# A change to a kernel

A Trainium2 kernel in raw Bass. Each change is traced through the code before it is run; then its result is given, and at the end why.

## The kernel

This version passes the check below. Parts that the changes do not touch are left out, as marked.

~~~python
from contextlib import ExitStack
import concourse.bass as bass
from concourse import mybir
F32 = mybir.dt.float32
I32 = mybir.dt.int32
ALU = mybir.AluOpType
ACT = mybir.ActivationFunctionType
AX = mybir.AxisListType
P = 128
SLOTS = 8
PAIRS = SLOTS // 2
MASKED = -1.0e9
ABSENT = -3.0e9
DEPTH = 4
MIN_CHUNKS = DEPTH + 1
PAD_KEY = 0.25
def build(nc, a, out):
    B, L = a["history"].shape
    LAST = a["hist_W"].shape[0] - 1
    D = a["hist_W"].shape[1]
    G = B // P
    MAXC = L // SLOTS
    T = G * MAXC + DEPTH
    LAST_KEY = -(LAST + 1.0)
    DUMMY = 2
    NK = (G * MAXC + MAXC) * SLOTS
    NU, NI = a["user_W"].shape[0], a["item_W"].shape[0]
    NC_, DC = a["cat_W"].shape
    ND, DD = a["dur_W"].shape
    H1, H2 = a["aW1"].shape
    FU, FI = a["user_dense"].shape[1], a["item_dense"].shape[1]
    M0, M1 = a["mW1"].shape
    X_USER, X_ITEM, X_UD = 0, D, 2 * D
    M_CAT, M_UD = 2 * D, 2 * D + DC + DD
    X_ID = X_UD + FU
    X_POOL = X_ID + FI
    XW = X_POOL + D
    XB = XW - P
    NV = -(-NC_ // P)
    KC = NC_ // NV
    CD = 32
    BF16 = mybir.dt.bfloat16
    N = PAIRS * P
    AW = D + 1
# ... lines 45 to 47 left out
    with ctx:
        def sb(name, shape, dt=F32):
            return ctx.enter_context(nc.sbuf_tensor(name, shape, dt))
        def psum(name, shape):
            return ctx.enter_context(nc.psum_tensor(name, shape, F32))
        def sem(name):
            return ctx.enter_context(nc.semaphore(name))
        hist_nat = sb("hist_nat", [P, G, L], I32)
        hist_ids = sb("hist_ids", [P, G + 1, L], I32)
        raw_ids = sb("raw_ids", [P, 4, G], I32)
        row_nat = sb("row_nat", [P, 4, G])
        rank_rows = sb("rank_rows", [P, 4, G])
        row_ids = sb("row_ids", [P, 4, G], I32)
        starts = sb("starts", [G, T])
        before_slots = sb("before_slots", [G, 1])
        end_slot = sb("end_slot", [G, 1])
        in_group = sb("in_group", [G, T])
# ... lines 65 to 73 left out
        ranked_i = sb("ranked_i", [P, G], I32)
        count_i = sb("count_i", [P, G], I32)
        rank_count = sb("rank_count", [P, G])
        place_i = sb("place_i", [P, G], I32)
        hist_row = sb("hist_row", [P, G], I32)
        is_at = sb("is_at", [P, G, G])
        picked = sb("picked", [P, 4, G, G])
        dense_nat = sb("dense_nat", [P, G, FU + FI])
        dense_pick = sb("dense_pick", [P, FU + FI, G])
        probs_pick = sb("probs_pick", [P, G, G])
        probs_nat = sb("probs_nat", [P, G])
        wrap_ids = sb("wrap_ids", [P, 4, G])
        scratch = sb("scratch", [P, max(G * L, 2 * G * P)])
        in_range = scratch[:, 0:G * L].rearrange("p (g l) -> p g l", g=G)
        wide = scratch[:, 0:2 * G * P].rearrange("p (k b) -> p k b", k=2)
# ... lines 89 to 100 left out
        rows_all = sb("rows_all", [P, NK], I32)
        vals_all = sb("vals_all", [P, NK])
# ... lines 103 to 112 left out
        hist_in = sb("hist_in", [P, DEPTH, SLOTS, D])
        hist_pe = sb("hist_pe", [P, SLOTS * D])
        rows_x = sb("rows_x", [P, 2, SLOTS + 1, AW])
# ... lines 116 to 125 left out
        x_all = sb("x_all", [P, G + 1, XW])
# ... lines 127 to 157 left out
        mw_cd = sb("mw_cd", [3 * CD, M0])
        mw0 = sb("mw0", [P, 2, M0])
# ... lines 160 to 172 left out
        ids_loaded = sem("ids_loaded")
# ... lines 174 to 179 left out
        hist0_gathered = sem("hist0_gathered")
        hist_gathered = sem("hist_gathered")
        consts_loaded = sem("consts_loaded")
        weights_loaded = sem("weights_loaded")
        dense_loaded = sem("dense_loaded")
        zeroed = sem("zeroed")
        pool_zeroed = sem("pool_zeroed")
        ids_ready = sem("ids_ready")
        emb_gathered = sem("emb_gathered")
        side_gathered = sem("side_gathered")
        setup_dve = sem("setup_dve")
        setup_pe = sem("setup_pe")
        bias_read = sem("bias_read")
        item_turned = sem("item_turned")
        item_kept = sem("item_kept")
        item_low = sem("item_low")
# ... lines 196 to 199 left out
        last_l3 = sem("last_l3")
        tables_loaded = sem("tables_loaded")
        mlp_loaded = sem("mlp_loaded")
        ids_wide = sem("ids_wide")
        wide_kept = sem("wide_kept")
        hot_ready = sem("hot_ready")
        dense_step = sem("dense_step")
        plan_ready = sem("plan_ready")
        w_ready = sem("w_ready")
        sorted_ = sem("sorted_")
        sorting = sem("sorting")
        sort_chain = sem("sort_chain")
        prep_step = sem("prep_step")
# ... lines 213 to 242 left out
        stored = sem("stored")
        def grouped(ap):
            return ap.rearrange("(p g) f -> p g f", g=G)
        def load_chunks(eng, g):
            return eng.value_load(plan[0:1, bass.ds(g, 1)], min_val=MIN_CHUNKS, max_val=MAXC)
        def load_before(eng, g):
            return eng.value_load(plan[0:1, bass.ds(g + 32, 1)], min_val=0, max_val=G * MAXC)
        turned = (psT, psX, psM0, psM1)
        last_ps = (psL1, psY)
        block = ctx.enter_context(nc.Block())
        N_CONST, N_WEIGHT, N_DENSE, N_TABLE, N_MLP = 4, 22, 2, 3, 12
        @block.sync
        def _(sp):
            for k in range(4):
                part = slice(k * (G // 4), (k + 1) * (G // 4))
                sp.dma_start(hist_nat[:, part, :], grouped(a["history"])[:, part, :]).then_inc(hist_loaded[k], 16)
            sp.dma_start(lanes[:, :], a["lanes"]).then_inc(consts_loaded, 16)
            sp.dma_start(ident[:, :], a["ident"]).then_inc(consts_loaded, 16)
            sp.dma_start(scan[:, :], a["scan"]).then_inc(consts_loaded, 16)
            sp.dma_start(starts[:, :], a["starts"]).then_inc(consts_loaded, 16)
            sp.dma_start(vocab[:, :], a["vocab"]).then_inc(tables_loaded, 16)
            sp.dma_start(dense_nat[:, :, 0:FU], grouped(a["user_dense"])).then_inc(dense_loaded, 16)
            sp.dma_start(dense_nat[:, :, FU:FU + FI], grouped(a["item_dense"])).then_inc(dense_loaded, 16)
            sp.wait_ge(slots_ready, 3)
            total = sp.value_load(plan[0:1, 32 + G:33 + G], min_val=G * MIN_CHUNKS, max_val=G * MAXC)
            rounds = sp.snap((total + (DEPTH - 1)) // DEPTH)
            for p in range(DEPTH):
                sp.wait_ge(sorted_, p + 1)
                sp.dma_start(idx[p][:, :], rows_all[:, p * SLOTS:(p + 1) * SLOTS]).then_inc(idx_loaded[p], 16)
            with sp.Fori(0, rounds) as i:
                for p in range(DEPTH):
                    count = sp.value_load(gathers_to[0:1, bass.ds(i * DEPTH + p, 1)], min_val=1, max_val=T * SLOTS)
                    sp.wait_ge(gathered[p], count * 16)
                    sp.sem_inc(landed, 1)
                    sp.wait_ge(sorted_, i * DEPTH + (DEPTH + 1 + p))
                    sp.dma_start(idx[p][:, :],
                                 rows_all[:, bass.ds(i * (DEPTH * SLOTS) + (DEPTH + p) * SLOTS, SLOTS)]
                                 ).then_inc(idx_loaded[p], 16)
            sp.sem_inc(landed, 1)
            last = sp.snap(rounds * 16 + 16)
            for p in range(DEPTH):
                sp.wait_ge(idx_loaded[p], last)
            sp.wait_ge(probs_ready, 2)
            sp.dma_start(out.rearrange("(p g) -> p g", g=G), probs_nat[:, :]).then_inc(stored, 16)
            sp.wait_ge(stored, 16)
        @block.gpsimd
        def _(pool):
            def rows(table, ids, dst):
                return pool.indirect_dma_start(
                    out=dst, out_offset=None, in_=table, in_offset=bass.IndirectOffsetOnAxis(ap=ids, axis=0))
            def slot_row(p, j):
                rows(a["hist_W"], idx[p][:, j:j + 1], hist_in[:, p, j, :]).then_inc(gathered[p], 16)
            pool.memset(vals_all[:, :], LAST_KEY)
            pool.memset(rows_x[:, :, :, :], 1.0)
            pool.memset(hist_in[:, :, :, :], 0.0)
            pool.memset(rows_all[:, :], LAST)
            pool.memset(hist_ids[:, G, :], LAST).then_inc(pool_zeroed, 1)
            pool.wait_ge(pool_zeroed, 1)
            pool.wait_ge(ranks_ready, 1)
            EARLY = 4
            def history(g):
                rows(a["history"], hist_row[:, g:g + 1], hist_ids[:, g, :]
                     ).then_inc(hist_gathered if g else hist0_gathered, 16)
            for g in range(EARLY):
                history(g)
            pool.wait_ge(ids_ready, 1)
            for g in range(G):
                rows(a["item_W"], row_ids[:, 1, g:g + 1], x_all[:, g + 1, X_ITEM:X_ITEM + D]).then_inc(emb_gathered, 16)
            for g in range(EARLY, G):
                history(g)
            for g in range(G):
                rows(a["user_W"], row_ids[:, 0, g:g + 1], x_all[:, g + 1, X_USER:X_USER + D]).then_inc(side_gathered, 16)
            pool.wait_ge(plan_ready, 1)
            pool.wait_ge(zeroed, 1)
            pool.wait_ge(slots_ready, 2)
            total = pool.value_load(plan[0:1, 32 + G:33 + G], min_val=G * MIN_CHUNKS, max_val=G * MAXC)
            with pool.Fori(0, pool.snap((total + (DEPTH - 1)) // DEPTH)) as i:
                for p in range(DEPTH):
                    pool.wait_ge(idx_loaded[p], (i + 1) * 16)
                    pool.wait_ge(copied, i * (2 * DEPTH) + (2 * p + 2))
                    pool.sem_inc(begun, 1)
                    used = pool.value_load(slots_of[0:1, bass.ds(i * DEPTH + p, 1)], min_val=1, max_val=SLOTS)
                    slot_row(p, 0)
                    with pool.If(used > SLOTS - 1):
                        for j in range(1, SLOTS):
                            slot_row(p, j)
                    with pool.Else():
                        for j in range(1, SLOTS - 1):
                            with pool.If(used > j):
                                slot_row(p, j)
        @block.scalar
        def _(act):
            wt = a["aW0"]
            Wh, Wt, Wp, Wd = (wt[k * D:(k + 1) * D, :] for k in range(4))
            for k, name in enumerate(("user_id", "item_id", "item_category", "item_dur_bkt")):
                act.dma_start(raw_ids[:, k, :], a[name].rearrange("(p g) -> p g", g=G)).then_inc(ids_loaded, 16)
            act.wait_ge(zeroed, 1)
            n = 0
            def load(dst, src):
                act.dma_start(dst, src).then_inc(weights_loaded, 16)
                return 1
            for h in range(2):
# ... lines 345 to 358 left out
            n += load(last_col[:, :], a["hist_W"][LAST:LAST + 1, :].rearrange("o f -> f o"))
            n += load(last_row[:, 0:D], a["hist_W"][LAST:LAST + 1, :].broadcast_to([P, D]))
            assert n == N_WEIGHT + 4
            act.dma_start(tab[0:KC, 0:NV, 0:DC], a["cat_W"].rearrange("(k p) f -> p k f", p=KC)
                          ).then_inc(tables_loaded, 16)
            act.dma_start(tab[0:ND, NV, DC:DC + DD], a["dur_W"]).then_inc(tables_loaded, 16)
            mlp_loads = [(mw_cd[k * CD:k * CD + DC + DD, :], a["mW0"][M_CAT:M_UD, :]) for k in range(3)]
            mlp_loads += [(mw0[:, 0, :], a["mW0"][0:P, :]), (mw0[0:XB, 1, :], a["mW0"][M_UD:M_UD + XB, :])]
            for h in range(2):
                mlp_loads += [(mw1[:, h, :], a["mW1"][h * P:(h + 1) * P, :]),
                              (mb0[:, h:h + 1], a["mb0"][h * P:(h + 1) * P].rearrange("(f o) -> f o", o=1))]
            mlp_loads += [(mw2[:, :], a["mW2"]), (mb1[:, :], a["mb1"].rearrange("(f o) -> f o", o=1)),
                          (mb2[:, :], a["mb2"].rearrange("(o f) -> o f", o=1).broadcast_to([P, 1]))]
            for dst, src in mlp_loads:
                act.dma_start(dst, src).then_inc(mlp_loaded, 16)
# ... lines 374 to 378 left out
            def keep_wide(r):
                act.wait_ge(ids_wide, r + 1)
                act.activation(wide[:, 0, r * N:(r + 1) * N], psL1[:, :], ACT.Copy)
                act.activation(wide[:, 1, r * N:(r + 1) * N], psL2[:, :], ACT.Copy).then_inc(wide_kept, 1)
# ... lines 383 to 400 left out
            keep_wide(2)
            keep_wide(3)
            act.wait_ge(mlp_loaded, 16 * N_MLP)
            def mlp_parts(slot, g1):
                def rows():
                    act.wait_ge(x_ready, g1)
                    act.wait_ge(dense_step, slot * 2 + 1)
                    act.activation(x_pe[:, :], x_all[:, slot, :] if isinstance(slot, int)
                                   else x_all[:, bass.ds(slot, 1), :].rearrange("p o f -> p (o f)"),
                                   ACT.Copy).then_inc(x_copied, 1)
                def transposed_rows():
                    act.wait_ge(xT_done, g1)
                    act.activation(xT[:, 0:P], psX[:, 0:P], ACT.Copy)
                    act.activation(xT[0:XB, P:2 * P], psX[0:XB, P:2 * P], ACT.Copy)
                    act.activation(cd_T[:, :], psX[0:3 * CD, 2 * P:3 * P], ACT.Copy).then_inc(xT_ready, 1)
                def layer0():
                    act.wait_ge(m0_done, g1)
                    act.activation(m0[:, 0:P], psM0[:, 0:P], ACT.Relu, bias=mb0[:, 0:1])
                    act.activation(m0[:, P:2 * P], psM0[:, P:2 * P], ACT.Relu, bias=mb0[:, 1:2]
                                   ).then_inc(m0_ready, 1)
                def layer1():
                    act.wait_ge(m1_done, g1)
                    act.activation(m1[:, :], psM1[:, 0:P], ACT.Relu, bias=mb1[:, :]).then_inc(m1_ready, 1)
                def logit():
                    act.wait_ge(y_done, g1)
                    dst = logits[:, slot:slot + 1] if isinstance(slot, int) else logits[:, bass.ds(slot, 1)]
                    act.activation(dst, psY[:, 0:1], ACT.Copy).then_inc(y_read, 1)
                return rows, transposed_rows, layer0, layer1, logit
            none = [lambda: None] * 5
            act.sem_inc(weighted, 1)
            act.wait_ge(side_gathered, 16 * G)
            act.wait_ge(pool_zeroed, 1)
            def rows_of(at):
                if isinstance(at, int):
                    return hist_in[:, at, :, :]
                return hist_in[:, bass.ds(at, 1), :, :].rearrange("p o j d -> p (o j) d")
            def copy_hist(at):
                act.activation(hist_pe[:, :].rearrange("p (j d) -> p j d", d=D), rows_of(at), ACT.Copy
                               ).then_inc(copied, 1)
            def copy_rows(at, half):
                dst = rows_x[:, half, 0:SLOTS, 0:D] if isinstance(half, int) else \
                    rows_x[:, bass.ds(half, 1), 0:SLOTS, 0:D].rearrange("p o j d -> p (o j) d")
                act.activation(dst, rows_of(at), ACT.Copy).then_inc(copied, 1)
# ... lines 444 to 484 left out
        def _(pe):
            pe.wait_ge(consts_loaded, 16 * N_CONST)
            pe.wait_ge(counts_ready, 1)
            pe.transpose(psX[0:G, 0:P], rank_count[:, :], ident[:, :]).then_inc(setup_pe, 1)
# ... lines 489 to 498 left out
            def widen(r):
                if r:
                    pe.wait_ge(wide_kept, r)
                for q in range(4):
                    g = 4 * r + q
                    pe.matmul(psL1[:, q * P:(q + 1) * P], rank_rows[:, 2, g:g + 1].broadcast_to([P, P]), ident[:, :],
                              start=True, stop=True)
                    ins = pe.matmul(psL2[:, q * P:(q + 1) * P], rank_rows[:, 3, g:g + 1].broadcast_to([P, P]),
                                    ident[:, :], start=True, stop=True)
                ins.then_inc(ids_wide, 1)
            pe.wait_ge(ids_ready, 1)
            widen(0)
            widen(1)
# ... lines 512 to 542 left out
            widen(3)
            pe.wait_ge(mlp_loaded, 16 * N_MLP)
            pe.wait_ge(wide_kept, G // 4)
            def transpose_rows():
                for q in range(PAIRS):
                    ins = pe.transpose(psT[:, q * P:(q + 1) * P], hist_pe[:, q * P:(q + 1) * P], ident[:, :])
                ins.then_inc(transposed, 1)
            def mlp_parts(slot, g1):
                def rows():
                    pe.wait_ge(x_copied, g1)
                    pe.transpose(psX[:, 0:P], x_pe[:, 0:P], ident[:, :])
                    pe.transpose(psX[0:XB, P:2 * P], x_pe[:, P:XW], ident[:, :])
                    pe.wait_ge(hot_ready, slot + 1)
                    for k in range(NV + 1):
                        rows = KC if k < NV else ND
                        ins = pe.matmul(psX[0:3 * CD, 2 * P:3 * P], tab_parts[0:rows, k, :], hot[0:rows, k, :],
                                        start=(k == 0), stop=(k == NV))
                    ins.then_inc(xT_done, 1)
                def layer0():
                    pe.wait_ge(xT_ready, g1)
                    for h in range(2):
                        pe.matmul(psM0[:, h * P:(h + 1) * P], mw0[:, 0, h * P:(h + 1) * P], xT[:, 0:P],
                                  start=True, stop=False)
                        pe.matmul(psM0[:, h * P:(h + 1) * P], mw0[0:XB, 1, h * P:(h + 1) * P],
                                  xT[0:XB, P:2 * P], start=False, stop=False)
                        ins = pe.matmul(psM0[:, h * P:(h + 1) * P], mw_cd[:, h * P:(h + 1) * P],
                                        cd_T[:, :], start=False, stop=True)
                    ins.then_inc(m0_done, 1)
                def layer1():
                    pe.wait_ge(m0_ready, g1)
                    for h in range(2):
                        ins = pe.matmul(psM1[:, 0:P], mw1[:, h, :], m0[:, h * P:(h + 1) * P],
                                        start=(h == 0), stop=(h == 1))
                    ins.then_inc(m1_done, 1)
                def logit():
                    pe.wait_ge(m1_ready, g1)
                    pe.matmul(psY[:, 0:1], m1[:, :], mw2[:, :], start=True, stop=True).then_inc(y_done, 1)
                return rows, layer0, layer1, logit
            none = [lambda: None] * 4
            def chunk(t, item, mlp=none):
# ... lines 583 to 589 left out
                rows()
                pe.wait_ge(copied, t * 2 + (2 * DEPTH + 3))
                transpose_rows()
                pe.wait_ge(h1_ready, t + 1)
# ... lines 594 to 607 left out
            pe.wait_ge(plan_ready, 1)
            pe.wait_ge(copied, 2 * DEPTH + 1)
            transpose_rows()
            with pe.Fori(0, G) as g:
# ... lines 612 to 621 left out
        def _(dve):
            step = [0]
            def chain(ins):
                step[0] += 1
                ins.then_inc(setup_dve, 1)
                dve.wait_ge(setup_dve, step[0])
# ... lines 628 to 634 left out
            dve.memset(tab[:, :, :], 0.0)
            dve.memset(last_row[:, D:AW], 1.0)
            dve.memset(logits[:, :], 0.0)
            dve.memset(plan[:, :], DUMMY)
            dve.memset(last_score[:, G:G + 1], 0.0).then_inc(zeroed, 1)
            dve.wait_ge(zeroed, 1)
            for k in range(4):
                part = slice(k * (G // 4), (k + 1) * (G // 4))
                dve.wait_ge(hist_loaded[k], 16)
                chain(dve.tensor_scalar(in_range[:, part, :], hist_nat[:, part, :], float(LAST), None, ALU.is_lt))
                ins = dve.tensor_reduce(row_count[:, part], in_range[:, part, :], AX.X, ALU.add)
            chain(ins)
            dve.wait_ge(consts_loaded, 16 * N_CONST)
            chain(dve.scalar_tensor_tensor(out=rank_key[:, :], in0=row_count[:, :], scalar=float(G),
                                           in1=lanes[:, 0:G], op0=ALU.mult, op1=ALU.add))
# ... lines 650 to 652 left out
            chain(dve.tensor_copy(ranked_i[:, :], ranked[:, :]))
            dve.tensor_scalar(count_i[:, :], ranked_i[:, :], G.bit_length() - 1, None, ALU.logical_shift_right)
            chain(dve.tensor_scalar(place_i[:, :], ranked_i[:, :], G - 1, None, ALU.bitwise_and))
            dve.tensor_copy(rank_count[:, :], count_i[:, :]).then_inc(counts_ready, 1)
            dve.tensor_scalar(hist_row[:, :], place_i[:, :], lanes[:, G:G + 1], None, ALU.add
                              ).then_inc(ranks_ready, 1)
            dve.wait_ge(ids_loaded, 64)
            sizes = (NU, NI, NC_, ND)
            for k in range(4):
                ins = dve.tensor_scalar(wrap_ids[:, k, :], raw_ids[:, k, :], 0.0, float(sizes[k]), ALU.is_lt, ALU.mult)
            chain(ins)
            chain(dve.tensor_tensor(wrap_ids[:, :, :], wrap_ids[:, :, :], raw_ids[:, :, :], ALU.add))
            for k in range(4):
                ins = dve.tensor_scalar(row_nat[:, k, :], wrap_ids[:, k, :], 0.0, float(sizes[k] - 1), ALU.max, ALU.min)
            chain(ins)
            chain(dve.tensor_tensor(
                is_at[:, :, :], ranked[:, :].rearrange("p (r o) -> p r o", o=1).broadcast_to([P, G, G]),
                rank_key[:, :].rearrange("p (o g) -> p o g", o=1).broadcast_to([P, G, G]), ALU.is_equal))
            for k in range(4):
                ins = dve.tensor_tensor(
                    picked[:, k, :, :], is_at[:, :, :],
                    row_nat[:, k, :].rearrange("p (o g) -> p o g", o=1).broadcast_to([P, G, G]), ALU.mult)
            chain(ins)
            chain(dve.tensor_reduce(rank_rows[:, :, :], picked[:, :, :, :], AX.X, ALU.add))
            dve.tensor_copy(row_ids[:, :, :], rank_rows[:, :, :]).then_inc(ids_ready, 1)
            dve.wait_ge(setup_pe, 1)
            chain(dve.tensor_reduce(max_col[:, :], psX[0:G, 0:P], AX.X, ALU.max))
            chain(dve.tensor_scalar(chunks_i[:, :], max_col[:, :], float(SLOTS - 1), None, ALU.add))
            chain(dve.tensor_scalar(chunks_i2[:, :], chunks_i[:, :], SLOTS.bit_length() - 1, None,
                                    ALU.logical_shift_right))
            dve.tensor_scalar(chunks_f[:, :], chunks_i2[:, :], float(MIN_CHUNKS), None, ALU.max
# ... lines 684 to 692 left out
            chain(dve.tensor_scalar(in_group[:, :], in_group[:, :], 0.0, float(SLOTS), ALU.max, ALU.min))
            dve.tensor_tensor(in_group[:, :], in_group[:, :], in_later[:, :], ALU.add).then_inc(slots_ready, 1)
            dve.wait_ge(slots_summed, 1)
            chain(dve.tensor_scalar(slots_of[:, :], psM1[0:1, 0:T], 1.0, None, ALU.max))
            dve.sem_inc(slots_ready, 1)
            PREP = 8
            def prepare(g, n0):
                ids = hist_ids[:, bass.ds(g, 1), :].rearrange("p o l -> p (o l)")
                dve.wait_ge(prep_step, n0)
                dve.tensor_scalar(key_wrap[:, :], ids, 0.0, float(LAST + 1), ALU.is_lt, ALU.mult
                                  ).then_inc(prep_step, 1)
                dve.wait_ge(prep_step, n0 + 1)
                dve.tensor_tensor(key_row[:, :], ids, key_wrap[:, :], ALU.add).then_inc(prep_step, 1)
                dve.wait_ge(prep_step, n0 + 2)
                dve.tensor_scalar(key_wrap[:, :], key_row[:, :], 0.0, float(LAST), ALU.max, ALU.min
                                  ).then_inc(prep_step, 1)
                dve.wait_ge(prep_step, n0 + 3)
                dve.tensor_scalar(key_row[:, :], key_wrap[:, :], -1.0, -1.0, ALU.mult, ALU.add
                                  ).then_inc(prep_step, 1)
                dve.tensor_scalar(pen_pad[:, :], ids, 0.0, PAD_KEY, ALU.is_equal, ALU.mult
                                  ).then_inc(prep_step, 1)
                dve.wait_ge(prep_step, n0 + 5)
                dve.tensor_tensor(key[:, :], key_row[:, :], pen_pad[:, :], ALU.add).then_inc(prep_step, 1)
                dve.wait_ge(prep_step, n0 + 6)
                dve.tensor_scalar(key_row[:, :], key[:, :], LAST_KEY, None, ALU.is_le).then_inc(prep_step, 1)
                dve.wait_ge(prep_step, n0 + 7)
                dve.tensor_reduce(n_last[:, bass.ds(g, 1)], key_row[:, :], AX.X, ALU.add).then_inc(prep_step, 1)
            def sort_step(k):
                flat = bass.ds(k * SLOTS, SLOTS)
                dve.max(top8[:, :], key[:, :]).then_inc(sort_chain, 1)
                dve.wait_ge(sort_chain, k * 3 + 1)
                dve.tensor_scalar(rows_all[:, flat], top8[:, :], -1.0, -1.0, ALU.mult, ALU.add
                                  ).then_inc(sorted_, 1)
                dve.tensor_scalar(vals_all[:, flat], top8[:, :], 1.0, None, ALU.mult).then_inc(sort_chain, 1)
                dve.match_replace(key[:, :], top8[:, :], key[:, :], LAST_KEY).then_inc(sort_chain, 1)
                dve.wait_ge(sort_chain, k * 3 + 3)
                dve.sem_inc(sorting, 1)
# ... lines 730 to 742 left out
            START = 4
            def start_score(g, n0):
                n = n_last[:, bass.ds(g, 1)]
                dve.tensor_scalar(has_last[:, :], n, 0.0, None, ALU.is_gt).then_inc(prep_step, 1)
                dve.wait_ge(prep_step, n0 + 1)
                dve.tensor_scalar(has_pen[:, :], has_last[:, :], -ABSENT, ABSENT, ALU.mult, ALU.add
                                  ).then_inc(prep_step, 1)
                dve.tensor_tensor(last_kept[:, :], last_score[:, bass.ds(g, 1)], has_last[:, :], ALU.mult
                                  ).then_inc(prep_step, 1)
                dve.wait_ge(prep_step, n0 + 3)
                dve.tensor_tensor(last_start[:, bass.ds(g, 1)], last_kept[:, :], has_pen[:, :], ALU.add
                                  ).then_inc(prep_step, 1)
            dve.wait_ge(weights_loaded, 16 * (N_WEIGHT + 4))
            dve.tensor_tensor(w_hist[:, :], w_hist[:, :], w_diff[:, :], ALU.add)
            dve.tensor_scalar(w_item[D:P, :], w_item[D:P, :], -1.0, None, ALU.mult)
            chain(dve.tensor_tensor(w_tmp[:, :], w_item[0:D, 0:D], w_diff_lo[:, :], ALU.subtract))
            dve.scalar_tensor_tensor(out=w_last[:, :], in0=w_prod[0:D, 0:D], scalar=last_col[:, :],
                                     in1=w_tmp[:, :], op0=ALU.mult, op1=ALU.add).then_inc(w_ready, 1)
            PER_GROUP = PREP + 4 + START
            dve.sem_inc(prep_step, 1)
            FIRST = 1
            dve.wait_ge(pool_zeroed, 1)
            dve.wait_ge(hist0_gathered, 16)
            with dve.Fori(0, 1) as z:
                n_first, k_first = load_chunks(dve, z), load_before(dve, z)
                prepare(z, z + FIRST)
                dve.wait_ge(prep_step, z + (FIRST + PREP))
                dve.sem_inc(sorting, 1)
                with dve.Fori(0, n_first) as c:
                    sort_step(k_first + c)
            chain(dve.tensor_copy(sums[0][:, :], slots_of[:, :]))
            shift, k = DEPTH, 0
            while shift < T:
                dve.tensor_copy(sums[1 - k][:, 0:shift], sums[k][:, 0:shift])
                chain(dve.tensor_tensor(sums[1 - k][:, shift:T], sums[k][:, shift:T], sums[k][:, 0:T - shift],
                                        ALU.add))
                shift, k = 2 * shift, 1 - k
            dve.tensor_copy(gathers_to[:, :], sums[k][:, :]).then_inc(slots_ready, 1)
            dve.wait_ge(tables_loaded, 16 * N_TABLE)
            rest = tab
            for k in range(3):
# ... lines 784 to 789 left out
            for r in range(G // 4):
                dve.wait_ge(item_kept, r + 1)
                dve.tensor_copy(itemT[D:P, r * N:(r + 1) * N], turned[r][0:D, :]).then_inc(item_low, 1)
            dve.wait_ge(last_l3, G // 4)
            chain(dve.tensor_scalar(last_score[:, 0:G], psS[:, 16:16 + G], b2[:, :], None, ALU.add))
            dve.wait_ge(dense_loaded, 16 * N_DENSE)
            dve.wait_ge(wide_kept, G // 4)
            dve.sem_inc(scores_read, 1)
            dve.sem_inc(pooled, 1)
            dve.sem_inc(dense_step, 1)
            dve.wait_ge(hist_gathered, 16 * (G - 1))
            def times_item(g, t):
                item = itemT[:, bass.ds(g * P, P)].rearrange("p (o n) -> p o n", o=1).broadcast_to([P, PAIRS, P])
                dve.wait_ge(hT_ready, t + 1)
                dve.tensor_tensor(pT[:, :].rearrange("p (q n) -> p q n", q=PAIRS),
                                  psT[:, :].rearrange("p (q n) -> p q n", q=PAIRS), item, ALU.mult
                                  ).then_inc(pT_ready, 1)
            def sum_before(t, half, other):
                dve.wait_ge(weighted, t + 1)
                dve.wait_ge(copied, t * 2 + 2 * DEPTH)
                dve.wait_ge(pooled, t + 1)
                dve.tensor_tensor(prod[:, :, :],
                                  rows_x[:, bass.ds(other, 1), :, :].rearrange("p o j f -> p (o j) f"),
                                  e9[:, :].rearrange("p (j o) -> p j o", o=1).broadcast_to([P, SLOTS + 1, AW]),
                                  ALU.mult).then_inc(soft_step, 1)
                dve.wait_ge(soft_step, t * 3 + 1)
                dve.tensor_reduce(rows_x[:, bass.ds(half, 1), SLOTS, :].rearrange("p o f -> p (o f)"),
                                  prod[:, :, :].rearrange("p j f -> p f j"), AX.X, ALU.add).then_inc(pooled, 1)
            def softmax(t):
                flat = bass.ds(t * SLOTS, SLOTS)
                dve.wait_ge(scored, t + 1)
                dve.scalar_tensor_tensor(out=score9[:, 0:SLOTS], in0=psS[:, 0:SLOTS], scalar=b2[:, :],
                                         in1=keep_all[:, flat], op0=ALU.add, op1=ALU.mult
                                         ).then_inc(scores_read, 1)
                dve.wait_ge(scores_read, t + 2)
                dve.tensor_tensor(score9[:, 0:SLOTS], score9[:, 0:SLOTS], pen_all[:, flat], ALU.add
                                  ).then_inc(soft_step, 1)
                dve.wait_ge(soft_step, t * 3 + 3)
                dve.tensor_reduce(neg_max[:, :], score9[:, :], AX.X, ALU.max, negate=True).then_inc(masked, 1)
            def go_on(g, t, half, other):
                times_item(g, t)
                sum_before(t, half, other)
                dve.tensor_scalar(score9[:, SLOTS:SLOTS + 1], neg_max[:, :], -1.0, None, ALU.mult
                                  ).then_inc(soft_step, 1)
            def pick_dense(g):
                dve.wait_ge(dense_step, g * 2 + 1)
                dve.tensor_tensor(dense_pick[:, :, :], dense_nat[:, :, :].rearrange("p g f -> p f g"),
                                  is_at[:, bass.ds(g, 1), :].broadcast_to([P, FU + FI, G]), ALU.mult
                                  ).then_inc(dense_step, 1)
                dve.wait_ge(dense_step, g * 2 + 2)
                dve.tensor_reduce(x_all[:, bass.ds(g + 1, 1), X_UD:X_POOL].rearrange("p o f -> p (o f)"),
                                  dense_pick[:, :, :], AX.X, ALU.add).then_inc(dense_step, 1)
            def find_ids(g):
                dve.wait_ge(xT_done, g + 1)
                for k in range(NV + 1):
                    ins = dve.tensor_scalar(hot[:, k, :], wide[:, k // NV, bass.ds(g * P, P)], vocab[:, k:k + 1],
                                            None, ALU.is_equal)
                ins.then_inc(hot_ready, 1)
            def finish(slot, half, t, n0):
                acc = rows_x[:, bass.ds(half, 1), SLOTS, :].rearrange("p o f -> p (o f)")
                dve.wait_ge(pooled, t + 2)
                dve.reciprocal(inv_sum[:, :], acc[:, D:AW]).then_inc(fin_step, 1)
                dve.wait_ge(fin_step, n0 + 1)
                dst = x_all[:, slot, X_POOL:XW] if isinstance(slot, int) else \
                    x_all[:, bass.ds(slot, 1), X_POOL:XW].rearrange("p o f -> p (o f)")
                dve.tensor_scalar(dst, acc[:, 0:D], inv_sum[:, :], None, ALU.mult).then_inc(x_ready, 1)
                return acc
            with dve.Fori(0, G) as g:
# ... lines 858 to 865 left out
                dve.wait_ge(x_ready, g + 1)
                dve.tensor_scalar(acc, last_row[:, :], n_last[:, bass.ds(g, 1)], None, ALU.mult).then_inc(fin_step, 1)
                dve.wait_ge(prep_step, steps + 8)
                dve.tensor_scalar(score9[:, SLOTS:SLOTS + 1], last_start[:, bass.ds(g, 1)], 1.0, None, ALU.mult
                                  ).then_inc(soft_step, 1)
                dve.wait_ge(fin_step, g * 2 + 2)
                softmax(before)
                t = dve.snap(before + 1)
                half = dve.compute_val(dve.snap(t % 2))
                go_on(g, t, half, dve.compute_val(dve.snap((t + 1) % 2)))
                pick_dense(g)
                prepare(g + 1, steps + 8)
                next_before = dve.value_load(plan[0:1, bass.ds(g + 33, 1)], min_val=0, max_val=G * MAXC)
                dve.wait_ge(prep_step, steps + 8 + PREP)
                dve.sem_inc(sorting, 1)
                sort_step(next_before + 0)
                softmax(t)
                sort_step(next_before + 1)
                find_ids(g)
                chunks = load_chunks(dve, g)
                with dve.If(g > G - 2):
                    dve.sem_inc(sorted_, 2 * DEPTH)
                next_chunks = dve.value_load(plan[0:1, bass.ds(g + 1, 1)], min_val=DUMMY, max_val=MAXC)
                with dve.Fori(2, chunks) as c:
                    t = dve.snap(before + c)
                    half = dve.compute_val(dve.snap(t % 2))
                    go_on(g, t, half, dve.compute_val(dve.snap((t + 1) % 2)))
                    with dve.If(c < next_chunks):
# ... lines 894 to 904 left out
            chain(dve.tensor_tensor(
                probs_pick[:, :, :], is_at[:, :, :].rearrange("p r g -> p g r"),
                probs[:, :].rearrange("p (o r) -> p o r", o=1).broadcast_to([P, G, G]), ALU.mult))
            dve.tensor_reduce(probs_nat[:, :], probs_pick[:, :, :], AX.X, ALU.add).then_inc(probs_ready, 1)
_NAMES = {
    "user_dense": "r_user_dense", "user_id": "r_user_id", "item_id": "r_item_id",
# ... lines 911 to 915 left out
def kernel(**inputs):
# ... lines 917 to 925 left out
    lanes = np.tile(np.arange(groups + 1, dtype=np.float32), (P, 1))
# ... lines 927 to 929 left out
    rows = arrays["cat_W"].shape[0] // pieces
# ... lines 931 to 934 left out
    arrays["starts"] = np.tile(np.arange(t, dtype=np.float32) * SLOTS, (groups, 1))
    args = {k: nc.dram_tensor(f"in_{k}", v.shape, mybir.dt.from_np(v.dtype), kind="ExternalInput").ap()
            for k, v in arrays.items()}
    out = nc.dram_tensor("out_y", [arrays["history"].shape[0]], F32, kind="ExternalOutput").ap()
# ... lines 939 to 942 left out
~~~

## The check

Each version is built for the chip and then run in the instruction-level simulator with its race detector on. The run must end, and the outputs must be finite and agree with the reference within bounds. A version can fail by a data race, a semaphore race, a deadlock, NaN or inf, wrong values, a read of memory that it has not written, or a refusal by the build. The simulator fills memory that was never written with NaN and refuses most reads of bytes that still belong to an earlier tile. The race detector takes semaphore waits and drains, with what follows from them, as order. Queue order serves between TensorE's matmuls and transposes, except in the row-tile case below; on another engine it does not order a compute instruction's write after an earlier compute instruction's read, whatever the distance. It also counts as data races, when nothing orders them, two engines on one PSUM bank and 32-partition quadrant, reads included; two matmuls from different row tiles of one tiling mode into one bank and quadrant; and two Pool instructions in which different Q7 cores both read or both write the same 16 partitions, the cores being counted from each operand's start partition. A wait on an engine's compute instruction covers its earlier compute instructions. Most reads of SBUF or PSUM bytes last written under another tensor's name are refused, padding included.

## Change 1, to the kernel above

~~~diff
--- before.py
+++ after.py
@@ -30,10 +30,12 @@
     H1, H2 = a["aW1"].shape
     FU, FI = a["user_dense"].shape[1], a["item_dense"].shape[1]
     M0, M1 = a["mW1"].shape
-    X_USER, X_ITEM, X_UD = 0, D, 2 * D
-    M_CAT, M_UD = 2 * D, 2 * D + DC + DD
-    X_ID = X_UD + FU
-    X_POOL = X_ID + FI
+    X_OWN = D + FU + FI
+    X_ITEM = X_OWN
+    X_POOL = X_ITEM + D
+    M_ITEM, M_CAT = D, 2 * D
+    M_DENSE = M_CAT + DC + DD
+    M_POOL = M_DENSE + FU + FI
     XW = X_POOL + D
     XB = XW - P
     NV = -(-NC_ // P)
@@ -55,6 +57,7 @@
         hist_nat = sb("hist_nat", [P, G, L], I32)
         hist_ids = sb("hist_ids", [P, G + 1, L], I32)
         raw_ids = sb("raw_ids", [P, 4, G], I32)
+        user_rows = sb("user_rows", [P, G], I32)
         row_nat = sb("row_nat", [P, 4, G])
         rank_rows = sb("rank_rows", [P, 4, G])
         row_ids = sb("row_ids", [P, 4, G], I32)
@@ -78,8 +81,8 @@
         hist_row = sb("hist_row", [P, G], I32)
         is_at = sb("is_at", [P, G, G])
         picked = sb("picked", [P, 4, G, G])
-        dense_nat = sb("dense_nat", [P, G, FU + FI])
-        dense_pick = sb("dense_pick", [P, FU + FI, G])
+        own_nat = sb("own_nat", [P, G, X_OWN])
+        own_pick = sb("own_pick", [P, X_OWN, G])
         probs_pick = sb("probs_pick", [P, G, G])
         probs_nat = sb("probs_nat", [P, G])
         wrap_ids = sb("wrap_ids", [P, 4, G])
@@ -183,10 +186,10 @@
         weights_loaded = sem("weights_loaded")
         dense_loaded = sem("dense_loaded")
         zeroed = sem("zeroed")
-        pool_zeroed = sem("pool_zeroed")
+        tail_zeroed = sem("tail_zeroed")
         ids_ready = sem("ids_ready")
         emb_gathered = sem("emb_gathered")
-        side_gathered = sem("side_gathered")
+        user_gathered = sem("user_gathered")
         setup_dve = sem("setup_dve")
         setup_pe = sem("setup_pe")
         bias_read = sem("bias_read")
@@ -203,7 +206,9 @@
         ids_wide = sem("ids_wide")
         wide_kept = sem("wide_kept")
         hot_ready = sem("hot_ready")
-        dense_step = sem("dense_step")
+        own_step = sem("own_step")
+        user_ready = sem("user_ready")
+        user_loaded = sem("user_loaded")
         plan_ready = sem("plan_ready")
         w_ready = sem("w_ready")
         sorted_ = sem("sorted_")
@@ -250,7 +255,7 @@
         turned = (psT, psX, psM0, psM1)
         last_ps = (psL1, psY)
         block = ctx.enter_context(nc.Block())
-        N_CONST, N_WEIGHT, N_DENSE, N_TABLE, N_MLP = 4, 22, 2, 3, 12
+        N_CONST, N_WEIGHT, N_DENSE, N_TABLE, N_MLP = 4, 22, 2, 3, 15
         @block.sync
         def _(sp):
             for k in range(4):
@@ -261,8 +266,8 @@
             sp.dma_start(scan[:, :], a["scan"]).then_inc(consts_loaded, 16)
             sp.dma_start(starts[:, :], a["starts"]).then_inc(consts_loaded, 16)
             sp.dma_start(vocab[:, :], a["vocab"]).then_inc(tables_loaded, 16)
-            sp.dma_start(dense_nat[:, :, 0:FU], grouped(a["user_dense"])).then_inc(dense_loaded, 16)
-            sp.dma_start(dense_nat[:, :, FU:FU + FI], grouped(a["item_dense"])).then_inc(dense_loaded, 16)
+            sp.dma_start(own_nat[:, :, D:D + FU], grouped(a["user_dense"])).then_inc(dense_loaded, 16)
+            sp.dma_start(own_nat[:, :, D + FU:X_OWN], grouped(a["item_dense"])).then_inc(dense_loaded, 16)
             sp.wait_ge(slots_ready, 3)
             total = sp.value_load(plan[0:1, 32 + G:33 + G], min_val=G * MIN_CHUNKS, max_val=G * MAXC)
             rounds = sp.snap((total + (DEPTH - 1)) // DEPTH)
@@ -292,12 +297,12 @@
                     out=dst, out_offset=None, in_=table, in_offset=bass.IndirectOffsetOnAxis(ap=ids, axis=0))
             def slot_row(p, j):
                 rows(a["hist_W"], idx[p][:, j:j + 1], hist_in[:, p, j, :]).then_inc(gathered[p], 16)
-            pool.memset(vals_all[:, :], LAST_KEY)
-            pool.memset(rows_x[:, :, :, :], 1.0)
-            pool.memset(hist_in[:, :, :, :], 0.0)
-            pool.memset(rows_all[:, :], LAST)
-            pool.memset(hist_ids[:, G, :], LAST).then_inc(pool_zeroed, 1)
-            pool.wait_ge(pool_zeroed, 1)
+            USERS_FIRST = 7
+            def users(first, end):
+                for g in range(first, end):
+                    rows(a["user_W"], user_rows[:, g:g + 1], own_nat[:, g, 0:D]).then_inc(user_gathered, 16)
+            pool.wait_ge(user_ready, 1)
+            users(0, USERS_FIRST)
             pool.wait_ge(ranks_ready, 1)
             EARLY = 4
             def history(g):
@@ -310,11 +315,11 @@
                 rows(a["item_W"], row_ids[:, 1, g:g + 1], x_all[:, g + 1, X_ITEM:X_ITEM + D]).then_inc(emb_gathered, 16)
             for g in range(EARLY, G):
                 history(g)
-            for g in range(G):
-                rows(a["user_W"], row_ids[:, 0, g:g + 1], x_all[:, g + 1, X_USER:X_USER + D]).then_inc(side_gathered, 16)
+            users(USERS_FIRST, G)
             pool.wait_ge(plan_ready, 1)
             pool.wait_ge(zeroed, 1)
             pool.wait_ge(slots_ready, 2)
+            pool.wait_ge(tail_zeroed, 1)
             total = pool.value_load(plan[0:1, 32 + G:33 + G], min_val=G * MIN_CHUNKS, max_val=G * MAXC)
             with pool.Fori(0, pool.snap((total + (DEPTH - 1)) // DEPTH)) as i:
                 for p in range(DEPTH):
@@ -335,7 +340,8 @@
             wt = a["aW0"]
             Wh, Wt, Wp, Wd = (wt[k * D:(k + 1) * D, :] for k in range(4))
             for k, name in enumerate(("user_id", "item_id", "item_category", "item_dur_bkt")):
-                act.dma_start(raw_ids[:, k, :], a[name].rearrange("(p g) -> p g", g=G)).then_inc(ids_loaded, 16)
+                act.dma_start(raw_ids[:, k, :], a[name].rearrange("(p g) -> p g", g=G)
+                              ).then_inc(ids_loaded if k else user_loaded, 16)
             act.wait_ge(zeroed, 1)
             n = 0
             def load(dst, src):
@@ -362,8 +368,13 @@
             act.dma_start(tab[0:KC, 0:NV, 0:DC], a["cat_W"].rearrange("(k p) f -> p k f", p=KC)
                           ).then_inc(tables_loaded, 16)
             act.dma_start(tab[0:ND, NV, DC:DC + DD], a["dur_W"]).then_inc(tables_loaded, 16)
-            mlp_loads = [(mw_cd[k * CD:k * CD + DC + DD, :], a["mW0"][M_CAT:M_UD, :]) for k in range(3)]
-            mlp_loads += [(mw0[:, 0, :], a["mW0"][0:P, :]), (mw0[0:XB, 1, :], a["mW0"][M_UD:M_UD + XB, :])]
+            mlp_loads = [(mw_cd[k * CD:k * CD + DC + DD, :], a["mW0"][M_CAT:M_DENSE, :]) for k in range(3)]
+            cut = P - X_ITEM
+            mlp_loads += [(mw0[0:D, 0, :], a["mW0"][0:D, :]),
+                          (mw0[D:X_OWN, 0, :], a["mW0"][M_DENSE:M_POOL, :]),
+                          (mw0[X_ITEM:P, 0, :], a["mW0"][M_ITEM:M_ITEM + cut, :]),
+                          (mw0[0:D - cut, 1, :], a["mW0"][M_ITEM + cut:M_CAT, :]),
+                          (mw0[D - cut:XB, 1, :], a["mW0"][M_POOL:M_POOL + D, :])]
             for h in range(2):
                 mlp_loads += [(mw1[:, h, :], a["mW1"][h * P:(h + 1) * P, :]),
                               (mb0[:, h:h + 1], a["mb0"][h * P:(h + 1) * P].rearrange("(f o) -> f o", o=1))]
@@ -404,7 +415,7 @@
             def mlp_parts(slot, g1):
                 def rows():
                     act.wait_ge(x_ready, g1)
-                    act.wait_ge(dense_step, slot * 2 + 1)
+                    act.wait_ge(own_step, slot * 2 + 1)
                     act.activation(x_pe[:, :], x_all[:, slot, :] if isinstance(slot, int)
                                    else x_all[:, bass.ds(slot, 1), :].rearrange("p o f -> p (o f)"),
                                    ACT.Copy).then_inc(x_copied, 1)
@@ -428,8 +439,7 @@
                 return rows, transposed_rows, layer0, layer1, logit
             none = [lambda: None] * 5
             act.sem_inc(weighted, 1)
-            act.wait_ge(side_gathered, 16 * G)
-            act.wait_ge(pool_zeroed, 1)
+            act.wait_ge(tail_zeroed, 1)
             def rows_of(at):
                 if isinstance(at, int):
                     return hist_in[:, at, :, :]
@@ -638,6 +648,11 @@
             dve.memset(plan[:, :], DUMMY)
             dve.memset(last_score[:, G:G + 1], 0.0).then_inc(zeroed, 1)
             dve.wait_ge(zeroed, 1)
+            dve.wait_ge(user_loaded, 16)
+            chain(dve.tensor_scalar(wrap_ids[:, 0, :], raw_ids[:, 0, :], 0.0, float(NU), ALU.is_lt, ALU.mult))
+            chain(dve.tensor_tensor(wrap_ids[:, 0, :], wrap_ids[:, 0, :], raw_ids[:, 0, :], ALU.add))
+            dve.tensor_scalar(user_rows[:, :], wrap_ids[:, 0, :], 0.0, float(NU - 1), ALU.max, ALU.min
+                              ).then_inc(user_ready, 1)
             for k in range(4):
                 part = slice(k * (G // 4), (k + 1) * (G // 4))
                 dve.wait_ge(hist_loaded[k], 16)
@@ -656,25 +671,25 @@
             dve.tensor_copy(rank_count[:, :], count_i[:, :]).then_inc(counts_ready, 1)
             dve.tensor_scalar(hist_row[:, :], place_i[:, :], lanes[:, G:G + 1], None, ALU.add
                               ).then_inc(ranks_ready, 1)
-            dve.wait_ge(ids_loaded, 64)
+            dve.wait_ge(ids_loaded, 48)
             sizes = (NU, NI, NC_, ND)
-            for k in range(4):
+            for k in range(1, 4):
                 ins = dve.tensor_scalar(wrap_ids[:, k, :], raw_ids[:, k, :], 0.0, float(sizes[k]), ALU.is_lt, ALU.mult)
             chain(ins)
-            chain(dve.tensor_tensor(wrap_ids[:, :, :], wrap_ids[:, :, :], raw_ids[:, :, :], ALU.add))
-            for k in range(4):
+            chain(dve.tensor_tensor(wrap_ids[:, 1:4, :], wrap_ids[:, 1:4, :], raw_ids[:, 1:4, :], ALU.add))
+            for k in range(1, 4):
                 ins = dve.tensor_scalar(row_nat[:, k, :], wrap_ids[:, k, :], 0.0, float(sizes[k] - 1), ALU.max, ALU.min)
             chain(ins)
             chain(dve.tensor_tensor(
                 is_at[:, :, :], ranked[:, :].rearrange("p (r o) -> p r o", o=1).broadcast_to([P, G, G]),
                 rank_key[:, :].rearrange("p (o g) -> p o g", o=1).broadcast_to([P, G, G]), ALU.is_equal))
-            for k in range(4):
+            for k in range(1, 4):
                 ins = dve.tensor_tensor(
                     picked[:, k, :, :], is_at[:, :, :],
                     row_nat[:, k, :].rearrange("p (o g) -> p o g", o=1).broadcast_to([P, G, G]), ALU.mult)
             chain(ins)
-            chain(dve.tensor_reduce(rank_rows[:, :, :], picked[:, :, :, :], AX.X, ALU.add))
-            dve.tensor_copy(row_ids[:, :, :], rank_rows[:, :, :]).then_inc(ids_ready, 1)
+            chain(dve.tensor_reduce(rank_rows[:, 1:4, :], picked[:, 1:4, :, :], AX.X, ALU.add))
+            dve.tensor_copy(row_ids[:, 1:4, :], rank_rows[:, 1:4, :]).then_inc(ids_ready, 1)
             dve.wait_ge(setup_pe, 1)
             chain(dve.tensor_reduce(max_col[:, :], psX[0:G, 0:P], AX.X, ALU.max))
             chain(dve.tensor_scalar(chunks_i[:, :], max_col[:, :], float(SLOTS - 1), None, ALU.add))
@@ -761,7 +776,7 @@
             PER_GROUP = PREP + 4 + START
             dve.sem_inc(prep_step, 1)
             FIRST = 1
-            dve.wait_ge(pool_zeroed, 1)
+            chain(dve.memset(vals_all[:, :], LAST_KEY))
             dve.wait_ge(hist0_gathered, 16)
             with dve.Fori(0, 1) as z:
                 n_first, k_first = load_chunks(dve, z), load_before(dve, z)
@@ -770,6 +785,8 @@
                 dve.sem_inc(sorting, 1)
                 with dve.Fori(0, n_first) as c:
                     sort_step(k_first + c)
+            dve.memset(hist_in[:, :, :, :], 0.0)
+            dve.memset(rows_x[:, :, :, :], 1.0).then_inc(tail_zeroed, 1)
             chain(dve.tensor_copy(sums[0][:, :], slots_of[:, :]))
             shift, k = DEPTH, 0
             while shift < T:
@@ -793,10 +810,11 @@
             dve.wait_ge(last_l3, G // 4)
             chain(dve.tensor_scalar(last_score[:, 0:G], psS[:, 16:16 + G], b2[:, :], None, ALU.add))
             dve.wait_ge(dense_loaded, 16 * N_DENSE)
+            dve.wait_ge(user_gathered, 16 * G)
             dve.wait_ge(wide_kept, G // 4)
             dve.sem_inc(scores_read, 1)
             dve.sem_inc(pooled, 1)
-            dve.sem_inc(dense_step, 1)
+            dve.sem_inc(own_step, 1)
             dve.wait_ge(hist_gathered, 16 * (G - 1))
             def times_item(g, t):
                 item = itemT[:, bass.ds(g * P, P)].rearrange("p (o n) -> p o n", o=1).broadcast_to([P, PAIRS, P])
@@ -831,14 +849,14 @@
                 sum_before(t, half, other)
                 dve.tensor_scalar(score9[:, SLOTS:SLOTS + 1], neg_max[:, :], -1.0, None, ALU.mult
                                   ).then_inc(soft_step, 1)
-            def pick_dense(g):
-                dve.wait_ge(dense_step, g * 2 + 1)
-                dve.tensor_tensor(dense_pick[:, :, :], dense_nat[:, :, :].rearrange("p g f -> p f g"),
-                                  is_at[:, bass.ds(g, 1), :].broadcast_to([P, FU + FI, G]), ALU.mult
-                                  ).then_inc(dense_step, 1)
-                dve.wait_ge(dense_step, g * 2 + 2)
-                dve.tensor_reduce(x_all[:, bass.ds(g + 1, 1), X_UD:X_POOL].rearrange("p o f -> p (o f)"),
-                                  dense_pick[:, :, :], AX.X, ALU.add).then_inc(dense_step, 1)
+            def pick_own(g):
+                dve.wait_ge(own_step, g * 2 + 1)
+                dve.tensor_tensor(own_pick[:, :, :], own_nat[:, :, :].rearrange("p g f -> p f g"),
+                                  is_at[:, bass.ds(g, 1), :].broadcast_to([P, X_OWN, G]), ALU.mult
+                                  ).then_inc(own_step, 1)
+                dve.wait_ge(own_step, g * 2 + 2)
+                dve.tensor_reduce(x_all[:, bass.ds(g + 1, 1), 0:X_OWN].rearrange("p o f -> p (o f)"),
+                                  own_pick[:, :, :], AX.X, ALU.add).then_inc(own_step, 1)
             def find_ids(g):
                 dve.wait_ge(xT_done, g + 1)
                 for k in range(NV + 1):
@@ -869,11 +887,11 @@
                 dve.tensor_scalar(score9[:, SLOTS:SLOTS + 1], last_start[:, bass.ds(g, 1)], 1.0, None, ALU.mult
                                   ).then_inc(soft_step, 1)
                 dve.wait_ge(fin_step, g * 2 + 2)
+                pick_own(g)
                 softmax(before)
                 t = dve.snap(before + 1)
                 half = dve.compute_val(dve.snap(t % 2))
                 go_on(g, t, half, dve.compute_val(dve.snap((t + 1) % 2)))
-                pick_dense(g)
                 prepare(g + 1, steps + 8)
                 next_before = dve.value_load(plan[0:1, bass.ds(g + 33, 1)], min_val=0, max_val=G * MAXC)
                 dve.wait_ge(prep_step, steps + 8 + PREP)
@@ -884,7 +902,9 @@
                 find_ids(g)
                 chunks = load_chunks(dve, g)
                 with dve.If(g > G - 2):
-                    dve.sem_inc(sorted_, 2 * DEPTH)
+                    end = bass.ds((next_before + DUMMY) * SLOTS, 2 * DEPTH * SLOTS)
+                    dve.tensor_scalar(rows_all[:, end], vals_all[:, end], 0.0, float(LAST), ALU.mult, ALU.add
+                                      ).then_inc(sorted_, 2 * DEPTH)
                 next_chunks = dve.value_load(plan[0:1, bass.ds(g + 1, 1)], min_val=DUMMY, max_val=MAXC)
                 with dve.Fori(2, chunks) as c:
                     t = dve.snap(before + c)
~~~

### Trace

1. The hunks, in order.
   - Column constants: X_OWN, X_ITEM, X_POOL, M_ITEM, M_DENSE, M_POOL replace the old ones.
   - New `user_rows`; `own_nat` and `own_pick` replace the dense pair.
   - Semaphores: `tail_zeroed`, `user_gathered`, `own_step`, `user_ready`, `user_loaded`. N_MLP becomes 15.
   - sync: dense loads go to `own_nat` columns D:X_OWN.
   - gpsimd: five memsets and `pool_zeroed` go; user gathers are split at 7; a `tail_zeroed` wait is added.
   - scalar: `user_loaded`, five `mw0` loads, waits changed.
   - vector: user ids first; ids 1:4; memsets of `vals_all`, `hist_in`, `rows_x`; `user_gathered` wait; `pick_own` moved; a `rows_all` tail write carrying `sorted_` += 8.

2. Columns and weights. XW = D + FU + FI + D + D, as before, so XB is unchanged. With cut = P - X_OWN, part 0 of `mw0` receives D + (X_OWN - D) + cut = P rows. Part 1 receives (D - cut) + D = 2D - cut rows, and XB = X_OWN + 2D - P is the same number. The row order of `mW0` (user, item, category and duration, dense, pool) is matched by the five sources. The load count is 3 + 5 + 4 + 3 = 15, which equals N_MLP.

3. User ids. `user_loaded` gets 16 from the k = 0 load alone, and `ids_loaded` gets 3 x 16 = 48, the new wait. The two chained instructions order `wrap_ids[:, 0, :]` before `user_rows` is formed, and Pool waits `user_ready`. Plane 0 of `row_nat`, `picked`, `rank_rows` and `row_ids` is now unwritten. The printed readers are the products that read `row_nat[:, k, :]` for k in `range(1, 4)`, the reduce over 1:4, the copy over 1:4, `row_ids[:, 1, ...]` and `rank_rows[:, 2, ...]` with `[:, 3, ...]`. None touches plane 0.

4. Own features. `own_nat[:, :, 0:D]` is written by G gathers and the rest by two loads. Vector waits `user_gathered` 16 * G and `dense_loaded` 32 before the loop, both full totals, as the Trainium skill's DMA page requires for landed data. In `pick_own(0)` the wait is 1 and the values become 2, then 3. For g = 1 the wait is 3, so the product buffer is not rewritten before the reduce. The last trip ends at 2G + 1. Scalar reads slot s at `own_step` >= 2s + 1, exactly after slot s was filled. The move ahead of `softmax(before)` writes slot g + 1 while scalar copies slot g, so no bytes meet.

5. Could the later memsets race or deadlock? `hist_in` and `rows_x` are cleared on Vector after the first sort, and `tail_zeroed` on the second covers the first. Pool waits it before any `slot_row`, and scalar before any history copy. From t = 1 on, Vector reads of `rows_x` follow `copied`, which follows scalar's wait; the earlier ones are ordered by the `chain` just after the memsets. The `chain` just after also orders later Vector writes. Vector needs `hist0_gathered` first; Pool issues that gather after `user_ready` and `ranks_ready`, both given earlier by Vector. No cycle appears in the printed lines.

6. `vals_all` was cleared by Pool; now `chain(dve.memset(vals_all...))` precedes every `sort_step`. The range read by the tail write is therefore written.

7. `rows_all` lost its memset. Which chunks does sync load? The last is (rounds - 1) * 4 + 7 = 4 * rounds + 3, at most total + 6. Group chunks fill 0..total - 1, the last trip's two `sort_step` calls fill total and total + 1, and `end` fills total + 2 .. total + 9. At g = G - 1, `next_before` is plan[32 + G] = total, so the base is right. A load of chunk total + 2 waits `sorted_` >= total + 3, reached only with the +8, now carried by the writing instruction. That hole is closed for the tail. The top bound needs MAXC >= 10 when total is at its maximum; L is not given. Whether an increment of 8 on a compute instruction is taken by the builder is also not settled: the Trainium skill's quick reference speaks of increments of 1 for compute.

8. The fifth removed memset was `pool.memset(hist_ids[:, G, :], LAST)`. Who writes those bytes now? `hist_ids` has G + 1 planes. `history(g)` runs for 0..3 and for 4..G - 1, so planes 0..G - 1 are gathered. The diff adds no memset of `hist_ids`; the added ones are on `vals_all`, `hist_in` and `rows_x`, and the tail write goes to `rows_all`.

9. Is plane G read? The loop is `with dve.Fori(0, G) as g`, and `prepare(g + 1, steps + 8)` stands unconditionally in it. First trip: plane 1. A middle trip, g = 7: plane 8. Last trip, g = G - 1: plane G. In it `ids = hist_ids[:, bass.ds(G, 1), :]` is the input of the first `tensor_scalar`, again of the `tensor_tensor` add and of the PAD_KEY comparison. The `If(g > G - 2)` comes later and does not guard it. All P partitions and L words are unwritten.

10. Could the garbage be harmless by value? The operand is int32, so a NaN bit pattern becomes a finite number, the wrap and clamp pin it to 0..LAST, and the sorted result fills only the two dummy chunks. An output could therefore stay right if the run went on. The check, however, names a read of unwritten memory as a failure in itself, and this one takes place on every schedule. Value masking does not give the bytes a writer.

11. Space: `own_nat` and `own_pick` grow by 2 * D * G words per partition together, and the total cannot be formed with declarations left out.

12. Weighing. The layout, counts and moved waits close. The certain fault is the last trip's read of `hist_ids[:, G, :]`, whose only printed writer was removed. The +8 increment and the chunk bound are less likely build refusals. The remaining doubt is whether an integer read of unwritten bytes is caught, since its value is clamped. The forecast is a refused read of never-written memory.

Verdict before the run: it reads memory that it has not written, or goes out of bounds (chance of passing: 27 in 100).

### Result

The version read memory that it had not written, or went out of bounds.

~~~text
RuntimeError: Attempt to read data for sbuf tensor hist_ids (id: 7) accessed memory that's uninitialized
~~~

## Trying a fix

Steps 8 and 9 found this fault. The message names `hist_ids`: at g = G - 1, `prepare(g + 1, steps + 8)` reads plane G, whose memset went with Pool's five. A repair must supply that plane's LAST values, on Vector, before the existing `chain` wait.

~~~diff
--- before.py
+++ after.py
@@ -777,4 +777,5 @@
             dve.sem_inc(prep_step, 1)
             FIRST = 1
+            dve.memset(hist_ids[:, G, :], LAST)
             chain(dve.memset(vals_all[:, :], LAST_KEY))
             dve.wait_ge(hist0_gathered, 16)
~~~

Plane G is now written on Vector, and the wait in `chain` on the following memset covers it before any `prepare`. The gathers write only planes 0 to G - 1, so no bytes meet, and no semaphore count or allocation changes. The run already got through the build. The remaining risk is a later fault at the end of the last trip: the `rows_all` tail, its bound of ten chunks, or ordering hidden in left-out lines. Chance of passing: 85 in 100.

The patched version passed the check.

The run confirms that one Vector write of plane G is enough under the check; the patched version was not run on a chip. The patch cures the fault that the message reports, adds no wait and gives up nothing of the change. "A repair must supply that plane's LAST values, on Vector" is too strong: a Pool memset that Vector waits for would also serve, as it did before the change. The rule asks only that the plane be written before it is read, and the printed lines do not show that the value must be LAST.

## Why change 1 failed

The deciding rule is the check's own: a Vector instruction's read of memory that was never written fails, whatever later instructions make of the value. Before the change, Pool's memset of the plane carried the `pool_zeroed` increment, and Vector's `dve.wait_ge(pool_zeroed, 1)` stood ahead of the first `prepare`.

On a chip the plane would hold stale int32 words. The wrap and the clamp hold each at 0 to LAST, the gather index stays legal, and `next_chunks` is DUMMY = 2, so only dummy chunks total and total + 1 take them. By the printed lines only the checker objects; some consumers are left out, and no chip run was made.

The trace in hindsight. The forecast was right; steps 8 and 9 decide the case, and both hold.

The pass of the patched version settles both doubts of step 7 for the simulator and the totals that the test reached: an increment of 2 * DEPTH = 8 on a compute instruction is accepted, and the `end` range fits `rows_all`. The space question of step 11 was already closed when the failing version got as far as running. The doubt in step 12, whether an unwritten integer read is caught, is settled by the message.

Step 10's harmlessness by value and step 4's claim that scalar copies slot g rest partly on left-out lines.

To carry over. When a change deletes a block of memsets, find for each slice that is still read another write that is ordered before the read, and run loops that prefetch `g + 1` to their last trip, where they reach the extra padding plane that no gather fills.
